# A change to a kernel

A Trainium2 kernel in raw Bass. Each change is traced through the code before it is run; then its result is given, and at the end why.

## The inputs

From the reference program:

~~~python
kernel_name = 'mk_perceiver_d1_seqx_r4_5a2f39'
~~~

The reference program's inputs, by name, type and shape:

~~~text
x: float32 [2, 256, 512]
ctx_2048: float32 [2, 4096, 512]
itok_BxS_0_1023: int32 [2, 256]
L0_xattn_W_kvc: float32 [512, 128]
L0_xattn_W_dq: float32 [512, 192]
L0_xattn_W_uq: float32 [192, 2048]
L0_xattn_W_qr: float32 [192, 1024]
L0_xattn_W_uk: float32 [128, 2048]
L0_xattn_W_kr: float32 [128, 64]
L0_xattn_W_uv: float32 [128, 2048]
L0_xattn_W_o: float32 [2048, 512]
L0_attn_Wq: float32 [512, 1024]
L0_attn_Wk: float32 [512, 512]
L0_attn_Wv: float32 [512, 512]
L0_attn_Wo: float32 [1024, 512]
L0_ffn_w_gate: float32 [1408, 512]
L0_ffn_w_up: float32 [1408, 512]
L0_ffn_w_down: float32 [512, 1408]
L0_ffn_up_reorder_index: int32 [512]
L0_ffn_down_reorder_index: int32 [1408]
~~~

## The kernel

This version passes the check below. Parts that the changes do not touch are left out, as marked.

~~~python
from contextlib import ExitStack, contextmanager
import numpy as np
import concourse.bass as bass
from concourse import mybir
F32 = mybir.dt.float32
BF16 = mybir.dt.bfloat16
I32 = mybir.dt.int32
U32 = mybir.dt.uint32
ALU = mybir.AluOpType
ACT = mybir.ActivationFunctionType
AX = mybir.AxisListType
P = 128
B, S, D = 2, 256, 512
LK = 4096
NT = B * S // P
TPB = S // P
DC = D // P
H, HD, KVC, QC, R = 16, 128, 128, 192, 64
QLO, QHI = P, QC - P
LOOKBACK = 8
WIN = LOOKBACK + 1
GQ = P // H
NG = P // GQ
GK = WIN * GQ
GN = 96
XSCALE = 1.0 / float(np.sqrt(np.float32(HD + R)))
NEG = -1e30
NH, NKV, AD = 16, 8, 64
REP = NH // NKV
SOFTCAP = 50.0
ASCALE = 256.0 ** -0.5
VW = 96
FI = 1408
FT = FI // NT
FCH = [(0, 128), (128, 128), (256, 96)]
NFC = NT * len(FCH)
FP8_MAX = 448.0
EPS = 1e-5
class Line:
    def __init__(self, name, sem, step):
        self.name, self.sem, self.step, self.n, self.base = name, sem, step, 0, 0
class Mark:
    def __init__(self, line, n, path):
        self.line, self.n, self.path = line, n, path
class Counter:
    def __init__(self, nc, es, plan):
        self.nc, self.es, self.plan = nc, es, plan
        self.new = {"K": {}, "opened": {}}
        self.lines, self.gates, self.stack, self.iters = {}, [], [], {}
        self.seen = {}
        self.eng = {"PE": nc.tensor, "ACT": nc.scalar, "DVE": nc.vector, "POOL": nc.gpsimd, "SP": nc.sync}
        self.spare = es.enter_context(nc.semaphore("s_spare"))
        for e in ("PE", "ACT", "DVE", "POOL"):
            self.line(e, 1)
    def line(self, name, step, software=False):
        assert not self.stack, "a line has to be made outside of the loops"
        ln = Line(name, self.es.enter_context(self.nc.semaphore("s_" + name)), step)
        self.lines[name] = ln
        off = 0 if software else max([k.get(name, 0) for k in self.plan["K"].values()] + [0])
        if off:
            self.nc.sync.sem_inc(ln.sem, off)
        ln.base = off
        return ln
    @property
    def path(self):
        return tuple(x[0] for x in self.stack)
    def done(self, line, ins, *gates):
        ln = self.lines[line]
        ins.then_inc(ln.sem, ln.step)
        ln.n += ln.step
        m = Mark(ln, ln.n, self.path)
        for g in gates:
            g.opened[-1][line] = m
        return m
    def wait(self, engs, *gates):
        for e in engs.split():
            for g in gates:
                for d in range(len(g.opened) - 1, -1, -1):
                    for m in g.opened[d].values():
                        self.wait_mark(e, m)
                    if g.opened[d]:
                        break
                    if d > 0:
                        for m in self.plan["opened"].get(self.stack[d - 1][0], {}).get(g.name, {}).values():
                            self.wait_mark(e, m, prev=True)
    def wait_mark(self, eng, mark, prev=False):
        key = (eng, mark.line.name, mark.path, prev)
        if self.seen.get(key, -1) >= mark.n:
            return
        self.seen[key] = mark.n
        ln = self.lines[mark.line.name]
        v = mark.n + ln.base
        active = {x[0]: x[1] for x in self.stack}
        expr = None
        for lp in mark.path:
            k = self.plan["K"].get(lp, {}).get(mark.line.name, 0)
            if lp in active:
                if k:
                    expr = active[lp] * k if expr is None else expr + active[lp] * k
            else:
                v += (self.iters[lp] - 1) * k
        if prev:
            v -= self.plan["K"].get(mark.path[-1], {}).get(mark.line.name, 0)
        self.eng[eng].wait_ge(ln.sem, v if expr is None else expr + v)
        if eng == "SP":
            self.hold(eng)
    def hold(self, *engs):
        for e in engs:
            self.eng[e].sem_inc(self.spare, 1)
    @contextmanager
    def loop(self, name, n):
# ... lines 112 to 114 left out
        with self.nc.Fori(0, n) as i:
            self.iters[name] = n
            self.stack.append((name, i))
            self.seen = {}
            for g in self.gates:
                g.opened.append({})
            yield i
            self.new["opened"][name] = {}
            for g in self.gates:
                inner = g.opened.pop()
                if inner:
# ... lines 126 to 135 left out
class Gate:
    def __init__(self, c, name):
        self.name = name
        self.opened = [{} for _ in range(len(c.stack) + 1)]
        c.gates.append(self)
class Buf:
    def __init__(self, c, name, t):
        self.c, self.name, self.t = c, name, t
        self.full, self.free = Gate(c, name + " full"), Gate(c, name + " free")
    def __getitem__(self, k):
        return self.t[k]
class Ring:
    def __init__(self, bufs):
        self.bufs, self.i, self.depth = bufs, 0, None
    def take(self):
        c = self.bufs[0].c
        if self.depth != c.path:
            self.depth, self.i = c.path, 0
        b = self.bufs[self.i % len(self.bufs)]
        self.i += 1
        return b
def build(nc, a, out, plan):
    with ExitStack() as es:
        c = Counter(nc, es, plan)
        T, A, V, G, SP = nc.tensor, nc.scalar, nc.vector, nc.gpsimd, nc.sync
        def sb(name, shape, dt=F32, scope=None):
            return Buf(c, name, (scope or es).enter_context(nc.sbuf_tensor(name, shape, dt)))
        banks = Ring([Buf(c, f"ps{i}", es.enter_context(nc.psum_tensor(f"ps{i}", [P, 512], F32))) for i in range(7)])
        psO = Buf(c, "psO", es.enter_context(nc.psum_tensor("psO", [P, 512], F32)))
        def dma_line(buf, software=False):
            ln = "d_" + buf.name
            if ln not in c.lines:
                c.line(ln, 16, software)
            return ln
        def load(buf, dst, src, eng="SP"):
            ln = dma_line(buf)
            h = c.eng[eng]
            with nc.allow_non_contiguous_dma(reason="strided weight or index layouts"):
                return c.done(ln, h.dma_start(dst, src), buf.full)
        wait, done = c.wait, c.done
        turn = [0]
        def evac(dst, dst_ap, bank, bank_ap, eng=None):
            if eng is None:
                eng = ("ACT", "DVE")[turn[0] % 2]
                turn[0] += 1
            wait(eng, bank.full)
            if eng == "ACT":
                ins = A.activation(dst_ap, bank_ap, ACT.Copy)
            else:
                ins = V.tensor_copy(dst_ap, bank_ap)
            return done(eng, ins, dst.full, bank.free)
        ident = sb("ident", [P, P])
        x1 = sb("x1", [P, NT * D])
        tab = sb("tab", [P, NT * P])
        half = sb("half", [P, 1])
        hN = sb("hN", [P, D])
        hT = sb("hT", [P, D])
        st = sb("st", [P, 12])
# ... lines 194 to 196 left out
        done("POOL", G.memset(half[:], -0.5), half.full)
        def layer_norm(xin, st=st, hN=hN):
            wait("DVE", x1.full)
            wait("POOL", half.full)
            wait("DVE", st.free)
            done("DVE", V.bn_stats(st[:, 0:6], xin), st.full)
            wait("DVE", st.full)
            c.hold("DVE")
            done("DVE", V.bn_aggr(st[:, 6:8], st[:, 0:6]), st.full)
            wait("DVE", st.full)
            done("DVE", V.tensor_scalar(st[:, 8:9], st[:, 7:8], EPS, None, ALU.add), st.full)
            wait("POOL", st.full)
            done("POOL", G.tensor_tensor(st[:, 9:10], st[:, 8:9], half[:], ALU.pow), st.full)
            wait("DVE", hN.free)
            wait("DVE", st.full)
            done("DVE", V.tensor_scalar(hN[:], xin, st[:, 6:7], st[:, 9:10], ALU.subtract, ALU.mult), hN.full, st.free, x1.free)
        def transpose_h():
            ps = banks.take()
            wait("PE", ps.free)
            wait("PE", hN.full)
            wait("PE", ident.full)
            for k in range(DC):
                ins = T.transpose(ps[:, k * P:(k + 1) * P], hN[:, k * P:(k + 1) * P], ident[:])
            done("PE", ins, ps.full, hN.free)
            wait("ACT", hT.free)
            evac(hT, hT[:], ps, ps[:], "ACT")
        def matmuls(parts, *gates):
            for o, terms in parts:
                for n, (l, rh) in enumerate(terms):
                    ins = T.matmul(o, l, rh, start=n == 0, stop=n == len(terms) - 1)
            return done("PE", ins, *gates)
        def rope(ps, heads, cs, sn, ra, rb, dst, dst_ap):
            hf = AD // 2
# ... lines 230 to 235 left out
            wait("DVE", rb.free)
            done("DVE", V.tensor_tensor(av, xv, cs.unsqueeze(1).to_broadcast([P, heads, AD]), ALU.mult), ra.full)
            for d0, s0 in ((0, hf), (hf, 0)):
                m = done("DVE", V.tensor_tensor(bv[:, :, d0:d0 + hf], xv[:, :, s0:s0 + hf],
                                              sn[:, d0:d0 + hf].unsqueeze(1).to_broadcast([P, heads, hf]), ALU.mult), rb.full, ps.free)
            wait("POOL", ra.full)
            wait("POOL", rb.full)
# ... lines 243 to 245 left out
        with ExitStack() as xs:
            xsb = lambda n, s, d=F32: sb(n, s, d, xs)
            g_lo = xsb("g_lo", [P, H * KVC])
            g_hi = xsb("g_hi", [P, H * KVC])
# ... lines 250 to 256 left out
            rt = xsb("rt", [P, WIN * 2 * R])
            segi = xsb("segi", [P, NT], I32)
            seg = xsb("seg", [P, NT + 1])
            beg = xsb("beg", [P, NT + 1])
            upos = xsb("upos", [P, NT])
            idxc = xsb("idxc", [P, 1], I32)
            idxr = xsb("idxr", [P, 1], I32)
            bstart = xsb("bstart", [P, NT + 1])
            pat = xsb("pat", [P, 2 * GK])
# ... lines 266 to 274 left out
            done("DVE", V.tensor_copy(seg[:, 0:NT], segi[:]), seg.full)
            wait("DVE", seg.full)
            done("DVE", V.tensor_copy(seg[:, NT:NT + 1], seg[:, 0:1]), seg.full)
            wait("DVE", seg.full)
            done("DVE", V.tensor_scalar(beg[:], seg[:], -float(LOOKBACK), 0.0, ALU.add, ALU.max), beg.full)
            wait("DVE", beg.full)
            done("DVE", V.tensor_scalar(beg[:], beg[:], float(LK - WIN), None, ALU.min), beg.full)
            wait("DVE", beg.full)
            done("DVE", V.tensor_tensor(upos[:], seg[:, 0:NT], beg[:, 0:NT], ALU.subtract), upos.full)
            def gather(t):
# ... lines 285 to 287 left out
                done("DVE", V.tensor_tensor(idxc[:], beg[:, bass.ds(t, 1)], bstart[:, bass.ds(t, 1)], ALU.add), idxc.full)
                done("DVE", V.tensor_copy(idxr[:], beg[:, bass.ds(t, 1)]), idxr.full)
                for buf, idx, src in ((cg, idxc, a["ctx"].rearrange("b s d -> (b s) d")), (rt, idxr, a["ktab"])):
                    ln = dma_line(buf, software=True)
                    wait("POOL", buf.free)
                    wait("POOL", idx.full)
                    c.hold("POOL")
                    done(ln, G.indirect_dma_start(buf[:], None, src, bass.IndirectOffsetOnAxis(ap=idx[:, 0:1], axis=0)),
                         buf.full, idx.free)
            gather(0)
# ... lines 298 to 309 left out
            done("DVE", V.tensor_copy(eg[:].rearrange("p (q h) -> p q h", h=H),
                                    ident[:].unsqueeze(2).to_broadcast([P, P, H])), eg.full)
            with ExitStack() as hs:
                HU = 4
# ... lines 314 to 321 left out
                with c.loop("heads", H // HU) as hi:
                    for s in range(HU):
                        w = sets[s]
                        col = hi * (HU * HD) + s * HD
                        for k, src in (("uq_lo", a["W_uq"][0:QLO, bass.ds(col, HD)]),
                                       ("uq_hi", a["W_uq"][QLO:QC, bass.ds(col, HD)]),
                                       ("uk", a["W_uk"][:, bass.ds(col, HD)]),
                                       ("uv", a["W_uv"][:, bass.ds(col, HD)]),
                                       ("wo", a["W_o"][bass.ds(col, HD), :])):
                            wait("SP", w[k].free)
                            load(w[k], w[k][:], src)
                        ps = banks.take()
                        wait("PE", ps.free)
# ... lines 335 to 379 left out
            def by_hq(buf, h0, n):
                return buf[:].rearrange("p (q h) -> p h q", h=H)[:, h0:h0 + n, :]
            with c.loop("tiles", NT) as ti:
                xin = x1[:, bass.ds(ti * D, D)]
# ... lines 384 to 387 left out
                uc = upos[:, bass.ds(ti, 1)]
                done("DVE", V.tensor_scalar(mtmp[:, 0:GK], pat[:, GK:], uc, NEG, ALU.is_gt, ALU.mult), mtmp.full)
                done("DVE", V.tensor_scalar(mtmp[:, GK:], pat[:, GK:], uc, -float(LOOKBACK), ALU.subtract, ALU.is_lt), mtmp.full)
                wait("DVE", mtmp.full)
                m1 = done("DVE", V.scalar_tensor_tensor(mtmp[:, GK:], mtmp[:, GK:], NEG, mtmp[:, 0:GK], ALU.mult, ALU.add), mtmp.full)
                wait("DVE", mtmp.full)
                done("DVE", V.tensor_tensor(msk[:, 0:GK], mtmp[:, GK:], pat[:, 0:GK], ALU.add), msk.full, mtmp.free)
                wait("PE", cg.full)
                wait("ACT DVE", kc.free)
                for s in range(WIN // 3):
# ... lines 398 to 412 left out
                    matmuls([(ps[:, 0:3 * P], [(wkvc[:, k * KVC:(k + 1) * KVC], cb[:, k * 3 * P:(k + 1) * 3 * P])
                                                   for k in range(DC)])], ps.full, cb.free)
                    src = ps[:, 0:3 * P].rearrange("p (j g q) -> p j g q", j=3, g=NG)
                    dst = kc[:, 0:NG * GK].rearrange("p (g j q) -> p j g q", g=NG, j=WIN)[:, 3 * s:3 * s + 3]
                    evac(kc, dst, ps, src, "DVE")
                wait("PE", rt.full)
                wait("ACT DVE", rtT.free)
# ... lines 420 to 462 left out
                for s in range(WIN // 3):
# ... lines 464 to 467 left out
                    done("DVE", V.tensor_tensor(kr[:, s * 3 * P:(s + 1) * 3 * P], ps[:, 0:3 * P],
                                              rtT[:, s * 3 * P:(s + 1) * 3 * P], ALU.mult), kr.full, ps.free, rtT.free)
                wait("ACT DVE", qr.free)
                wait("PE", qn.full)
# ... lines 472 to 483 left out
                def scores(n):
# ... lines 485 to 491 left out
                    p, s = pr.take(), sm.take()
                    sv = ps[:, 0:4 * GN].rearrange("p (g k) -> p g k", g=4)[:, :, 0:GK]
                    pv = p[:].rearrange("p (g k) -> p g k", g=4)
                    wait("DVE", ps.full)
                    wait("DVE", s.free)
                    wait("DVE", p.free)
                    done("DVE", V.tensor_reduce(s[:, 0:4], sv, AX.X, ALU.max), s.full)
                    wait("DVE", s.full)
                    done("DVE", V.tensor_tensor(pv, sv, s[:, 0:4].unsqueeze(2).to_broadcast([P, 4, GK]), ALU.subtract), p.full, ps.free)
                    wait("ACT", p.full)
                    done("ACT", A.activation(p[:], p[:], ACT.Exp, scale=XSCALE), p.full)
                    wait("DVE", p.full)
                    done("DVE", V.tensor_reduce(s[:, 4:8], pv, AX.X, ALU.add), s.full)
# ... lines 505 to 507 left out
                    wait("POOL", p.full)
                    done("POOL", G.tensor_tensor(pv, pv, s[:, 8:12].unsqueeze(2).to_broadcast([P, 4, GK]), ALU.mult), p.full, s.free)
                    return p
                def values(n, p):
                    ps = banks.take()
# ... lines 513 to 522 left out
                    wait("PE", q.full)
                    matmuls([(ps[:, i * P:(i + 1) * P], [(kn[:, (4 * n + i) * P:(4 * n + i + 1) * P],
                                                              q[:, i * P:(i + 1) * P])]) for i in range(4)], ps.full, q.free, kn.free)
                    evac(oc, oc[:, n * 512:(n + 1) * 512], ps, ps[:])
                def key_rows(n):
                    ps = banks.take()
                    wait("PE", ps.free)
                    for i in range(4):
                        g = 4 * n + i
                        ins = T.transpose(ps[0:GK, i * P:(i + 1) * P], kc[:, g * GK:(g + 1) * GK], ident[:])
                    done("PE", ins, ps.full, kc.free)
                    evac(kn, kn[0:GK, n * 512:(n + 1) * 512], ps, ps[0:GK, :])
                wait("ACT DVE", oc.free)
                wait("ACT DVE", kn.free)
                p0 = scores(0)
                key_rows(0)
                p1 = scores(1)
                key_rows(1)
                key_rows(2)
                wait("PE", kn.full)
                values(0, p0)
                p2 = scores(2)
                key_rows(3)
                wait("PE", kn.full)
                values(1, p1)
                p3 = scores(3)
                values(2, p2)
                values(3, p3)
                wait("PE", psO.free)
                wait("PE", oc.full)
                wait("PE", vo.full)
                ov = oc[:].rearrange("p (q h) -> p h q", h=H)
                matmuls([(psO[:], [(ov[:, h, :], vo[:, h * D:(h + 1) * D]) for h in range(H)])], psO.full, oc.free)
                wait("DVE", psO.full)
                done("DVE", V.tensor_tensor(xin, psO[:], xin, ALU.add), x1.full, psO.free)
        for e in ("PE", "ACT", "DVE", "POOL", "SP"):
            for o in ("PE", "ACT", "DVE", "POOL", "d_cg", "d_rt"):
                c.wait_mark(e, Mark(c.lines[o], c.lines[o].n, ()))
        qwg = sb("qwg", [P, DC * FI], BF16)
        qwu = sb("qwu", [P, DC * FI], BF16)
        qwd = sb("qwd", [P, NFC * D], BF16)
        wsg = sb("wsg", [P, FI])
        wsu = sb("wsu", [P, FI])
        wsd = sb("wsd", [P, D])
        identb = sb("identb", [P, P], BF16)
        ones = sb("ones", [P, P])
        done("DVE", V.tensor_copy(identb[:], ident[:]), identb.full)
        done("POOL", G.memset(ones[:], 1.0), ones.full)
        zeroed = done("POOL", G.memset(qwd[:], 0.0), qwd.full)
        def quant_scale(src, src_ap, segs, y, y_ap, s, *gates):
            rows = src_ap.shape[0]
            sv = src_ap.rearrange("p (s n) -> p s n", s=segs)
            yv = y_ap.rearrange("p (s n) -> p s n", s=segs)
            top, mul, inv, sc = (s[0:rows, i * 2:i * 2 + segs] for i in range(4))
            wait("DVE", src.full, s.free)
            done("DVE", V.tensor_reduce(top, sv, AX.X, ALU.max, apply_absolute_value=True), s.full)
            wait("DVE", s.full)
            done("DVE", V.reciprocal(inv, top), s.full)
            wait("DVE", s.full)
            done("DVE", V.tensor_scalar(mul, inv, FP8_MAX, None, ALU.mult), s.full)
            scaled = done("DVE", V.tensor_scalar(sc, top, 1.0 / FP8_MAX, None, ALU.mult), s.full)
            wait("ACT", src.full, s.full, y.free)
            for i in range(segs):
                done("ACT", A.activation(yv[:, i], sv[:, i], ACT.Copy, scale=mul[:, i:i + 1]), y.full, src.free, s.free, *gates)
            return sc
        def quant_magic(y, y_ap, m, m_ap):
            wait("DVE", y.full, m.free)
            done("DVE", V.tensor_scalar(m_ap.bitcast(U32), y_ap.bitcast(U32), 0x7F800000, 0x00400000,
                                        ALU.bitwise_and, ALU.bitwise_or), m.full)
            wait("DVE", m.full)
            done("DVE", V.tensor_scalar(m_ap, m_ap, 1.5 * 2.0 ** -6, 2.0 ** 20, ALU.max, ALU.mult), m.full)
            wait("POOL", m.full, y.full)
            done("POOL", G.tensor_tensor(y_ap, y_ap, m_ap, ALU.add), y.full)
        def quant_out(y, y_ap, m, m_ap, dst, dst_ap):
            wait("DVE", y.full, m.full, dst.free)
            done("DVE", V.tensor_tensor(dst_ap, y_ap, m_ap, ALU.subtract), dst.full, y.free, m.free)
        def diagonal(s, scale_ap, rows, dg):
            wait("DVE", dg.free, s.full, ident.full)
            done("DVE", V.tensor_scalar(dg[0:rows, 0:rows], ident[0:rows, 0:rows], scale_ap, None, ALU.mult), dg.full, s.free)
        def spread(dg, rows, dst, dst_ap):
            ps = banks.take()
            wait("PE", ps.free, dg.full, ones.full)
            matmuls([(ps[:, 0:rows], [(ones[0:rows, :], dg[0:rows, 0:rows])])], ps.full, dg.free)
            evac(dst, dst_ap, ps, ps[:, 0:rows], "ACT")
        with ExitStack() as ss:
            ssb = lambda n, s, d=F32: sb(n, s, d, ss)
            wk, wv = ssb("wk", [P, DC * NKV * AD]), ssb("wv", [P, DC * NKV * AD])
            wao = ssb("wao", [P, 8 * D])
            sn = ssb("sn", [P, NH * 2 * AD])
            kn2 = ssb("kn2", [P, NKV * P])
            sa, sbb = ssb("sa", [P, 512]), ssb("sbb", [P, 512])
            qT = ssb("qT", [P, NH * S])
            kT = ssb("kT", [P, NKV * S])
            v1 = ssb("v1", [P, TPB * NKV * VW])
            px = Ring([ssb(f"px{i}", [P, 3 * REP * P]) for i in range(2)])
            tri = ssb("tri", [P, P])
            rden = Ring([ssb(f"rden{i}", [P, 2 * REP]) for i in range(2)])
            yn = ssb("yn", [P, TPB * NH * AD])
            yT = ssb("yT", [P, NH * AD])
            wr = [ssb(f"wr{i}", [P, FI]) for i in range(4)]
            wm = ssb("wm", [P, FI])
            wsc = [ssb(f"wsc{i}", [P, 8]) for i in range(3)]
            di = [ssb(f"di{i}", [P, 1], I32) for i in range(3)]
            wb = ssb("wb", [P, FI], BF16)
            dgs = [ssb(f"dg{i}", [P, P]) for i in range(2)]
            for buf in di:
                dma_line(buf)
            for buf in wr:
                if buf is wr[len(FCH)]:
                    c.line("d_" + buf.name, 16)
                else:
                    c.line("g_" + buf.name, 16, software=True)
            load(wk, wk[:].rearrange("p (k n) -> p k n", k=DC), a["Wk"].rearrange("(k p) n -> p k n", p=P))
            load(wv, wv[:].rearrange("p (k n) -> p k n", k=DC), a["Wv"].rearrange("(k p) n -> p k n", p=P))
            load(wao, wao[:].rearrange("p (k n) -> p k n", k=8), a["Wo"].rearrange("(k p) n -> p k n", p=P))
            load(tri, tri[:], a["tri"])
            v1v = v1[:].rearrange("p (x w) -> p x w", w=VW)
            done("DVE", V.memset(v1v[:, :, AD:AD + 1], 1.0), v1.full)
            vz = done("DVE", V.memset(v1v[:, :, AD + 1:], 0.0), v1.full)
            for e in ("PE", "ACT", "DVE"):
                c.wait_mark(e, vz)
                c.wait_mark(e, zeroed)
            NPC = TPB * (len(FCH) + 1)
            def piece(b, p):
                ti, s = b * TPB + p // (len(FCH) + 1), p % (len(FCH) + 1)
                o, n = FCH[s] if s < len(FCH) else (None, P)
                return ti, o, n, wr[p % 4], wm, wsc[p % 3]
            def fetch_index(b, p):
                ti, o, n, _, _, _ = piece(b, p)
                if o is not None:
                    d = di[p % 3]
                    wait("SP", d.free)
                    load(d, d[0:n, :], a["d_idx"].rearrange("(n o) -> n o", o=1)[bass.ds(ti * FT + o, n), :])
            def fetch(b, p):
                ti, o, n, w, _, _ = piece(b, p)
                if o is None:
                    wait("SP", w.free)
                    done("d_" + w.name, SP.dma_start(w[:], a["w_down"][bass.ds(ti * P, P), :]), w.full)
                    return
                d = di[p % 3]
                wait("POOL", w.free, d.full)
                for i, src in enumerate((a["w_gate"], a["w_up"])):
                    c.hold("POOL")
                    done("g_" + w.name, G.indirect_dma_start(w[0:n, i * D:(i + 1) * D], None, src,
                                                             bass.IndirectOffsetOnAxis(ap=d[0:n, 0:1], axis=0)), w.full)
            def piece_scale(b, p):
                _, o, n, w, _, s = piece(b, p)
                ap = w[:] if o is None else w[0:n, 0:2 * D]
                quant_scale(w, ap, 1 if o is None else 2, w, ap, s, *([] if o is None else [di[p % 3].free]))
            def piece_magic(b, p):
                _, o, n, w, m, _ = piece(b, p)
                e = FI if o is None else 2 * D
                quant_magic(w, w[0:n, 0:e], m, m[0:n, 0:e])
            def piece_out(b, p):
                _, o, n, w, m, s = piece(b, p)
                e = FI if o is None else 2 * D
                quant_out(w, w[0:n, 0:e], m, m[0:n, 0:e], wb, wb[0:n, 0:e])
                for i in range(1 if o is None else 2):
                    diagonal(s, s[0:n, 6 + i:7 + i], n, dgs[i])
            def piece_transpose(b, p):
                ti, o, n, _, _, s = piece(b, p)
                if o is None:
                    spread(dgs[0], P, wsd, wsd[:, bass.ds(ti * P, P)])
                    wait("PE", wb.full, identb.full)
                    for i in range(NT):
                        ps = banks.take()
                        wait("PE", ps.free)
                        pb = ps[:].bitcast(BF16)
                        for k, (o, n) in enumerate(FCH):
                            ins = T.transpose(pb[0:n, k * P:(k + 1) * P], wb[:, i * FT + o:i * FT + o + n], identb[:])
                        done("PE", ins, ps.full, wb.free)
                        qv = qwd[:].rearrange("p (c o) -> p c o", o=D)
                        pv = pb[:, 0:3 * P].rearrange("p (s o) -> p s o", s=3)
                        evac(qwd, qv[:, 3 * i:3 * i + 2, bass.ds(ti * P, P)], ps, pv[:, 0:2, :], "ACT")
                        evac(qwd, qv[0:FCH[2][1], 3 * i + 2, bass.ds(ti * P, P)], ps, pv[0:FCH[2][1], 2, :], "ACT")
                    return
                for i, (qw, ws) in enumerate(((qwg, wsg), (qwu, wsu))):
                    spread(dgs[i], n, ws, ws[:, bass.ds(ti * FT + o, n)])
                    ps = banks.take()
                    wait("PE", ps.free, wb.full, identb.full)
                    pb = ps[:].bitcast(BF16)
                    for k in range(DC):
                        ins = T.transpose(pb[:, k * P:k * P + n], wb[0:n, i * D + k * P:i * D + (k + 1) * P], identb[0:n, 0:n])
                    done("PE", ins, ps.full, wb.free)
                    evac(qw, qw[:].rearrange("p (k m) -> p k m", k=DC)[:, :, bass.ds(ti * FT + o, n)], ps,
                         pb[:, 0:DC * P].rearrange("p (k m) -> p k m", k=DC)[:, :, 0:n], "ACT")
            with c.loop("batches", B) as b:
                def slot(k, before=lambda: None):
                    if 0 <= k - 3 < NPC:
                        piece_transpose(b, k - 3)
                    before()
                    if 0 <= k - 2 < NPC:
                        piece_out(b, k - 2)
                    if 0 <= k - 1 < NPC:
                        piece_magic(b, k - 1)
                    if k < NPC:
                        piece_scale(b, k)
                    if k + 2 < NPC:
                        fetch(b, k + 2)
                    if k + 3 < NPC:
                        fetch_index(b, k + 3)
                def project(t, between):
                    ti = b * TPB + t
                    cos, sin = tab[:, bass.ds(ti * P, AD)], tab[:, bass.ds(ti * P + AD, AD)]
                    wait("PE", hT.full, wq.full, wk.full, wv.full)
                    wait("POOL", sn.free)
                    for n in range(2):
                        ps = banks.take()
                        wait("PE", ps.free)
                        matmuls([(ps[:], [(hT[:, k * P:(k + 1) * P], wq[:, k * 1024 + n * 512:k * 1024 + (n + 1) * 512])
                                          for k in range(DC)])], ps.full, hT.free)
                        rope(ps, 8, cos, sin, sa, sbb, sn, sn[:, n * 1024:(n + 1) * 1024])
                    ps = banks.take()
                    wait("PE", ps.free)
                    matmuls([(ps[:], [(hT[:, k * P:(k + 1) * P], wk[:, k * 512:(k + 1) * 512]) for k in range(DC)])], ps.full, hT.free)
                    wait("DVE", ps.full, kn2.free)
                    kv = ps[:].rearrange("p (h d) -> p h d", h=NKV)
                    ko = kn2[:].rearrange("p (h d) -> p h d", h=NKV)
                    done("DVE", V.tensor_tensor(ko[:, :, 0:AD], kv, cos.unsqueeze(1).to_broadcast([P, NKV, AD]), ALU.mult), kn2.full)
                    for d0, s0 in ((0, AD // 2), (AD // 2, 0)):
                        done("DVE", V.tensor_tensor(ko[:, :, AD + d0:AD + d0 + AD // 2], kv[:, :, s0:s0 + AD // 2],
                                                    sin[:, d0:d0 + AD // 2].unsqueeze(1).to_broadcast([P, NKV, AD // 2]), ALU.mult), kn2.full, ps.free)
                    ps = banks.take()
                    wait("PE", ps.free)
                    matmuls([(ps[:], [(hT[:, k * P:(k + 1) * P], wv[:, k * 512:(k + 1) * 512]) for k in range(DC)])], ps.full, hT.free)
                    evac(v1, v1[:, t * (NKV * VW):(t + 1) * (NKV * VW)].rearrange("p (h w) -> p h w", w=VW)[:, :, 0:AD], ps,
                         ps[:].rearrange("p (h d) -> p h d", h=NKV), "ACT")
                    between()
                    for src, dst, quads in ((kn2, kT, 2), (sn, qT, 4)):
                        wait("PE", src.full)
                        for n in range(quads):
                            ps = banks.take()
                            wait("PE", ps.free)
                            for i in range(4):
                                ins = T.transpose(ps[:, i * P:(i + 1) * P], src[:, (4 * n + i) * P:(4 * n + i + 1) * P], ident[:])
                            done("PE", ins, ps.full, src.free)
                            evac(dst, dst[:].rearrange("p (h s) -> p h s", s=S)[:, 4 * n:4 * n + 4, t * P:(t + 1) * P], ps,
                                 ps[:].rearrange("p (h q) -> p h q", h=4))
                for p in range(3):
                    fetch_index(b, p)
                fetch(b, 0)
                fetch(b, 1)
                wait("ACT DVE", qT.free, kT.free, v1.free)
                layer_norm(x1[:, bass.ds(b * (TPB * D), D)])
                transpose_h()
                def second_norm():
                    layer_norm(x1[:, bass.ds(b * (TPB * D) + D, D)])
                    transpose_h()
                project(0, second_norm)
                slot(0)
                project(1, lambda: None)
                slot(1)
                wait("PE", qT.full)
# ... lines 776 to 778 left out
                def att_scores(kh):
# ... lines 780 to 798 left out
                    for d in (d0, d1):
                        done("POOL", G.tensor_tensor(d, d, tri[:].unsqueeze(1).to_broadcast([P, REP, P]), ALU.mult), x.full)
                    return x
                def att_values(kh, x):
                    y = banks.take()
# ... lines 804 to 813 left out
                    wait("DVE", rd.free)
                    yv = y[:, 0:2 * REP * VW].rearrange("p (t r w) -> p t r w", t=TPB, w=VW)
                    done("DVE", V.reciprocal(rd[:], y[:, AD:AD + (2 * REP - 1) * VW + 1:VW]), rd.full)
                    wait("DVE", rd.full)
                    done("DVE", V.tensor_tensor(
                        yn[:].rearrange("p (t r w) -> p t r w", t=TPB, w=AD)[:, :, kh * REP:(kh + 1) * REP, :], yv[:, :, :, 0:AD],
                        rd[:].rearrange("p (t r) -> p t r", t=TPB).unsqueeze(3).to_broadcast([P, TPB, REP, AD]), ALU.mult), yn.full, y.free, rd.free)
                xs_ = {0: att_scores(0)}
                for kh in range(NKV):
                    def step(kh=kh):
                        if kh + 1 < NKV:
                            xs_[kh + 1] = att_scores(kh + 1)
                        att_values(kh, xs_[kh])
                    slot(TPB + kh, step)
                slot(TPB + NKV)
                assert TPB + NKV - 3 >= NPC - 1
                wait("PE", yn.full)
                wait("PE", wao.full)
                for qt in range(TPB):
                    wait("ACT DVE", yT.free)
                    for n in range(2):
                        ps = banks.take()
                        wait("PE", ps.free)
                        for i in range(4):
                            o = qt * NH * AD + (4 * n + i) * P
                            ins = T.transpose(ps[:, i * P:(i + 1) * P], yn[:, o:o + P], ident[:])
                        done("PE", ins, ps.full, yn.free)
                        evac(yT, yT[:, n * 512:(n + 1) * 512], ps, ps[:])
                    wait("PE", psO.free)
                    wait("PE", yT.full)
                    matmuls([(psO[:], [(yT[:, k * P:(k + 1) * P], wao[:, k * D:(k + 1) * D]) for k in range(8)])], psO.full, yT.free)
                    xo = x1[:, bass.ds(b * (TPB * D) + qt * D, D)]
                    wait("DVE", psO.full)
                    done("DVE", V.tensor_tensor(xo, psO[:], xo, ALU.add), x1.full, psO.free)
        for e in ("PE", "ACT", "DVE", "POOL", "SP"):
            for o in ("PE", "ACT", "DVE", "POOL"):
                c.wait_mark(e, Mark(c.lines[o], c.lines[o].n, ()))
        TU = 2
        tiles = [dict(
            st=sb(f"st_{u}", [P, 12]), hN=sb(f"hN_{u}", [P, D]), xq=sb(f"xq_{u}", [P, D], BF16),
            xm=sb(f"xm_{u}", [P, D]), xs=sb(f"xs_{u}", [P, 8]), xqT=sb(f"xqT_{u}", [P, D], BF16),
            g=[sb(f"g{i}_{u}", [P, FT]) for i in range(NT)], t=[sb(f"t{i}_{u}", [P, FT]) for i in range(NT)],
            tops=sb(f"tops_{u}", [P, NT]), ts=sb(f"ts_{u}", [P, 4]),
            tq=[sb(f"tq{i}_{u}", [P, FT], BF16) for i in range(NT)],
            tqT=[sb(f"tqT{i}_{u}", [P, len(FCH) * P], BF16) for i in range(NT)],
            ot=sb(f"ot_{u}", [P, D])) for u in range(TU)]
        for tile in tiles:
            c.line("d_" + tile["ot"].name, 16)
            for b_ in tile["tqT"]:
                zeroed = done("POOL", G.memset(b_[:], 0.0), b_.full)
        for e in ("ACT", "DVE"):
            c.wait_mark(e, zeroed)
        wait("DVE", x1.full)
        def ffn(ti, w):
            xin = x1[:, bass.ds(ti * D, D)]
            hN, xq, xm, xs, xqT, ts, ot = (w[k] for k in ("hN", "xq", "xm", "xs", "xqT", "ts", "ot"))
            layer_norm(xin, w["st"], hN)
            yield
            quant_scale(hN, hN[:], 1, hN, hN[:], xs)
            yield
            quant_magic(hN, hN[:], xm, xm[:])
            yield
            quant_out(hN, hN[:], xm, xm[:], xq, xq[:])
            ps = banks.take()
            wait("PE", ps.free, xq.full, identb.full)
            pb = ps[:].bitcast(BF16)
            for k in range(DC):
                ins = T.transpose(pb[:, k * P:(k + 1) * P], xq[:, k * P:(k + 1) * P], identb[:])
            done("PE", ins, ps.full, xq.free)
            wait("ACT", xqT.free)
            evac(xqT, xqT[:], ps, pb[:, 0:D], "ACT")
            yield
            wait("PE", xqT.full, qwg.full, qwu.full)
            for i, (g, t) in enumerate(zip(w["g"], w["t"])):
                o = i * FT
                pg, pu = banks.take(), banks.take()
                for ps, qw in ((pg, qwg), (pu, qwu)):
                    wait("PE", ps.free)
                    matmuls([(ps[:, 0:FT], [(xqT[:, k * P:(k + 1) * P], qw[:, k * FI + o:k * FI + o + FT]) for k in range(DC)])],
                            ps.full, xqT.free)
                wait("ACT", pg.full, xs.full, g.free)
                done("ACT", A.activation(g[:], pg[:, 0:FT], ACT.Copy, scale=xs[:, 6:7]), g.full, pg.free, xs.free)
                wait("DVE", pu.full, wsu.full, xs.full, t.free)
                done("DVE", V.scalar_tensor_tensor(t[:], pu[:, 0:FT], xs[:, 6:7], wsu[:, o:o + FT], ALU.mult, ALU.mult),
                     t.full, pu.free, xs.free)
                wait("POOL", g.full, wsg.full)
                done("POOL", G.tensor_tensor(g[:], g[:], wsg[:, o:o + FT], ALU.mult), g.full)
            yield
            tops = w["tops"]
            wait("DVE", tops.free)
            for i, (g, t) in enumerate(zip(w["g"], w["t"])):
                wait("ACT", g.full)
                done("ACT", A.activation(g[:], g[:], ACT.Silu), g.full)
                wait("DVE", g.full, t.full)
                done("DVE", V.tensor_tensor(t[:], t[:], g[:], ALU.mult), t.full, g.free)
                wait("DVE", t.full)
                done("DVE", V.tensor_reduce(tops[:, i:i + 1], t[:], AX.X, ALU.max, apply_absolute_value=True), tops.full)
            yield
            wait("DVE", tops.full, ts.free)
            done("DVE", V.tensor_reduce(ts[:, 0:1], tops[:], AX.X, ALU.max), ts.full, tops.free)
            wait("DVE", ts.full)
            done("DVE", V.reciprocal(ts[:, 3:4], ts[:, 0:1]), ts.full)
            wait("DVE", ts.full)
            done("DVE", V.tensor_scalar(ts[:, 1:2], ts[:, 3:4], FP8_MAX, None, ALU.mult), ts.full)
            done("DVE", V.tensor_scalar(ts[:, 2:3], ts[:, 0:1], 1.0 / FP8_MAX, None, ALU.mult), ts.full)
            for t in w["t"]:
                wait("ACT", ts.full, t.full)
                done("ACT", A.activation(t[:], t[:], ACT.Copy, scale=ts[:, 1:2]), t.full, ts.free)
# ... lines 922 to 941 left out
            wait("DVE", psO.full, ts.full, wsd.full, ot.free)
            done("DVE", V.scalar_tensor_tensor(ot[:], psO[:], ts[:, 2:3], wsd[:], ALU.mult, ALU.mult), ot.full, psO.free, ts.free)
            wait("POOL", ot.full)
            done("POOL", G.tensor_tensor(ot[:], ot[:], xin, ALU.add), ot.full)
# ... lines 946 to 951 left out
        for tile in tiles:
            ln = c.lines["d_" + tile["ot"].name]
            c.wait_mark("SP", Mark(ln, ln.n, ()))
        return c.new
def constants():
    f = np.float32
    half = R // 2
    inv = (1.0 / 10000.0 ** (np.arange(half, dtype=np.float64) / half)).astype(f)
    ang = (np.arange(LK, dtype=f)[:, None] * inv).astype(f)
    cos, sin = np.cos(ang), np.sin(ang)
    ktab = np.concatenate([cos, cos, -sin, sin], axis=1).astype(f)
    q = np.arange(P)
    own = np.where((np.arange(GK)[None, :] % GQ) == (q[:, None] % GQ), 0.0, NEG)
    place = np.broadcast_to(np.arange(GK) // GQ, (P, GK))
    tiles = np.minimum(np.arange(NT + 1), NT) % NT
    return {
        "eye": np.eye(P, dtype=f),
        "tri": np.triu(np.ones((P, P), f)),
# ... lines 970 to 974 left out
NAMES = {
# ... lines 976 to 982 left out
def kernel(**inputs):
# ... lines 984 to 987 left out
    def program(plan):
        nc = bacc.Bacc("TRN2", target_bir_lowering=False, num_devices=1)
        a = {k[3:]: nc.dram_tensor(k, v.shape, mybir.dt.from_np(v.dtype), kind="ExternalInput").ap()
             for k, v in arrays.items()}
        out = nc.dram_tensor("out_0", (B, S, D), F32, kind="ExternalOutput").ap()
        return nc, build(nc, a, out, plan)
    _, plan = program({"K": {}, "opened": {}})
    nc, _ = program(plan)
    r = run(nc, [arrays], core_ids=[0])
    return r.results[0]["out_0"]
~~~

## The check

Each version is built for the chip and then run in the instruction-level simulator with its race detector on. The run must end, and the outputs must be finite and agree with the reference within bounds. A version can fail by a data race, a semaphore race, a deadlock, NaN or inf, wrong values, a read of memory that it has not written, or a refusal by the build. The simulator fills memory that was never written with NaN and refuses most reads of bytes that still belong to an earlier tile.

## Change 1, to the kernel above

~~~diff
--- before.py
+++ after.py
@@ -569,10 +569,9 @@
         done("DVE", V.tensor_copy(identb[:], ident[:]), identb.full)
         done("POOL", G.memset(ones[:], 1.0), ones.full)
         zeroed = done("POOL", G.memset(qwd[:], 0.0), qwd.full)
-        def quant_scale(src, src_ap, segs, y, y_ap, s, *gates):
+        def quant_top(src, src_ap, segs, s):
             rows = src_ap.shape[0]
             sv = src_ap.rearrange("p (s n) -> p s n", s=segs)
-            yv = y_ap.rearrange("p (s n) -> p s n", s=segs)
             top, mul, inv, sc = (s[0:rows, i * 2:i * 2 + segs] for i in range(4))
             wait("DVE", src.full, s.free)
             done("DVE", V.tensor_reduce(top, sv, AX.X, ALU.max, apply_absolute_value=True), s.full)
@@ -580,11 +579,15 @@
             done("DVE", V.reciprocal(inv, top), s.full)
             wait("DVE", s.full)
             done("DVE", V.tensor_scalar(mul, inv, FP8_MAX, None, ALU.mult), s.full)
-            scaled = done("DVE", V.tensor_scalar(sc, top, 1.0 / FP8_MAX, None, ALU.mult), s.full)
+            done("DVE", V.tensor_scalar(sc, top, 1.0 / FP8_MAX, None, ALU.mult), s.full)
+        def quant_scale(src, src_ap, segs, y, y_ap, s, *gates):
+            rows = src_ap.shape[0]
+            sv = src_ap.rearrange("p (s n) -> p s n", s=segs)
+            yv = y_ap.rearrange("p (s n) -> p s n", s=segs)
+            mul = s[0:rows, 2:2 + segs]
             wait("ACT", src.full, s.full, y.free)
             for i in range(segs):
                 done("ACT", A.activation(yv[:, i], sv[:, i], ACT.Copy, scale=mul[:, i:i + 1]), y.full, src.free, s.free, *gates)
-            return sc
         def quant_magic(y, y_ap, m, m_ap):
             wait("DVE", y.full, m.free)
             done("DVE", V.tensor_scalar(m_ap.bitcast(U32), y_ap.bitcast(U32), 0x7F800000, 0x00400000,
@@ -622,7 +625,7 @@
             wr = [ssb(f"wr{i}", [P, FI]) for i in range(4)]
             wm = ssb("wm", [P, FI])
             wsc = [ssb(f"wsc{i}", [P, 8]) for i in range(3)]
-            di = [ssb(f"di{i}", [P, 1], I32) for i in range(3)]
+            di = [ssb(f"di{i}", [P, 1], I32) for i in range(4)]
             wb = ssb("wb", [P, FI], BF16)
             dgs = [ssb(f"dg{i}", [P, P]) for i in range(2)]
             for buf in di:
@@ -650,7 +653,7 @@
             def fetch_index(b, p):
                 ti, o, n, _, _, _ = piece(b, p)
                 if o is not None:
-                    d = di[p % 3]
+                    d = di[p % 4]
                     wait("SP", d.free)
                     load(d, d[0:n, :], a["d_idx"].rearrange("(n o) -> n o", o=1)[bass.ds(ti * FT + o, n), :])
             def fetch(b, p):
@@ -659,16 +662,19 @@
                     wait("SP", w.free)
                     done("d_" + w.name, SP.dma_start(w[:], a["w_down"][bass.ds(ti * P, P), :]), w.full)
                     return
-                d = di[p % 3]
+                d = di[p % 4]
                 wait("POOL", w.free, d.full)
                 for i, src in enumerate((a["w_gate"], a["w_up"])):
                     c.hold("POOL")
                     done("g_" + w.name, G.indirect_dma_start(w[0:n, i * D:(i + 1) * D], None, src,
                                                              bass.IndirectOffsetOnAxis(ap=d[0:n, 0:1], axis=0)), w.full)
+            def piece_top(b, p):
+                _, o, n, w, _, s = piece(b, p)
+                quant_top(w, w[:] if o is None else w[0:n, 0:2 * D], 1 if o is None else 2, s)
             def piece_scale(b, p):
                 _, o, n, w, _, s = piece(b, p)
                 ap = w[:] if o is None else w[0:n, 0:2 * D]
-                quant_scale(w, ap, 1 if o is None else 2, w, ap, s, *([] if o is None else [di[p % 3].free]))
+                quant_scale(w, ap, 1 if o is None else 2, w, ap, s, *([] if o is None else [di[p % 4].free]))
             def piece_magic(b, p):
                 _, o, n, w, m, _ = piece(b, p)
                 e = FI if o is None else 2 * D
@@ -711,12 +717,14 @@
                     if 0 <= k - 3 < NPC:
                         piece_transpose(b, k - 3)
                     before()
+                    if 0 <= k - 1 < NPC:
+                        piece_scale(b, k - 1)
                     if 0 <= k - 2 < NPC:
                         piece_out(b, k - 2)
+                    if k < NPC:
+                        piece_top(b, k)
                     if 0 <= k - 1 < NPC:
                         piece_magic(b, k - 1)
-                    if k < NPC:
-                        piece_scale(b, k)
                     if k + 2 < NPC:
                         fetch(b, k + 2)
                     if k + 3 < NPC:
@@ -869,6 +877,7 @@
             hN, xq, xm, xs, xqT, ts, ot = (w[k] for k in ("hN", "xq", "xm", "xs", "xqT", "ts", "ot"))
             layer_norm(xin, w["st"], hN)
             yield
+            quant_top(hN, hN[:], 1, xs)
             quant_scale(hN, hN[:], 1, hN, hN[:], xs)
             yield
             quant_magic(hN, hN[:], xm, xm[:])
~~~

### Trace

1. The diff, hunk by hunk.
   - `quant_scale` splits. `quant_top(src, src_ap, segs, s)` keeps the DVE work: the reduce, reciprocal, `mul` and `sc`. `quant_scale` keeps the ACT copies, recomputes `mul = s[0:rows, 2:2 + segs]` and returns nothing.
   - `di` grows from 3 to 4 buffers of `[P, 1]` I32. The `dma_line` loop over `di` therefore makes one more semaphore.
   - `fetch_index`, `fetch` and the `di[...].free` gate in `piece_scale` index `p % 4`.
   - `piece_top` is new and calls `quant_top` on the piece's `wr` and `wsc`.
   - `slot(k)` becomes transpose(k-3), before, scale(k-1), out(k-2), top(k), magic(k-1), fetch(k+2), fetch_index(k+3).
   - `ffn` calls `quant_top(hN, hN[:], 1, xs)` before `quant_scale`.

2. Columns and names after the split. The old tuple used `s[0:rows, i*2:i*2+segs]`: top at 0, mul at 2, inv at 4, sc at 6. The new `mul` slice starts at 2, and `diagonal` reads `6 + i`. The columns agree for segs 1 and 2. The printed callers, `piece_scale` and `ffn`, discard the return value. Part of `ffn` is left out, and no printed line uses a returned `sc`. `scaled` was not read on any printed line.

3. Does ACT scale a piece before its multiplier exists, or overwrite `w` while DVE still reduces it? `quant_top` issues four DVE instructions, each with `done("DVE", ..., s.full)`. The gate keeps the last mark, the one on `sc`. `quant_scale` has `wait("ACT", src.full, s.full, y.free)`. That wait needs DVE's count to include all four, so the reduce has read `w` and `mul` is written. Inside `quant_top` the waits on `s.full` before the reciprocal and before `mul` remain. `sc` reads only `top`, completed two waits earlier. Both operations are ordered.

4. `slot` by hand, with NPC = 8.
   - Slot 0: top(0), fetch(2), and fetch_index(3), which does nothing because piece 3 has `o is None`.
   - Slot 1: scale(0), top(1), magic(0), fetch(3), fetch_index(4).
   - Slot 2: scale(1), out(0), top(2), magic(1), fetch(4), fetch_index(5).
   - Slot 5: transpose(2), scale(4), out(3), top(5), magic(4), fetch(7).
   - Slot 8: transpose(5), scale(7), out(6), magic(7).
   - Slot 9: transpose(6), out(7). Slot 10: transpose(7).

   The calls run to `slot(TPB + NKV)`, slot 10, so every piece goes through all stages in the order top, scale, magic, out, transpose.

5. Is `wsc[p % 3]` still deep enough now that scale is a slot later? top(3) in slot 3 writes `wsc[0]`. Its users for piece 0 are ACT scale(0) in slot 1 and the DVE diagonals of out(0) in slot 2; both put marks on `s.free`. `quant_top` waits `s.free`, which at that point holds ACT's scale(0) and DVE's diagonal. transpose(0) in slot 3 reads `dgs`, not `wsc`. In the next batch, top(0) finds an empty inner dict and waits on the plan's previous-iteration marks, those of piece 6 for `wsc[0]`. Three buffers suffice.

6. `wr[p % 4]`. fetch(4) in slot 2 refills `wr[0]`. Its uses by piece 0: DVE reduce in slot 0, ACT scale in slot 1, magic in slot 1, out(0) in slot 2 before the fetch. POOL waits `w.free`, holding ACT's mark and out(0)'s DVE mark. The reduce carries no `w.free` mark of its own, but out(0) is later on the DVE count, so its mark includes it. The POOL add is covered as well, since out waits `y.full`. For `wr[3]`, SP waits the same gate before `w_down` is loaded. At slot 5, fetch(7) comes after out(3).

7. `wm` is single. magic(k-1) waits `m.free`, set by out(k-2), which still comes earlier in the same slot. In slot 2 out(0) reads `wm`, then magic(1) overwrites it. out(0) also waits `m.full` and `y.full`, whose marks at that moment belong to magic(0). The moved top(k) between them touches only `wr[k % 4]` and `wsc[k % 3]`, different buffers from those of k-1 and k-2.

8. `di[p % 4]`: can the index be overwritten while a gather still reads it? The free mark comes from ACT's scale(p), now in slot p+1. fetch_index(p+4) also falls in slot p+1, and scale is emitted first: scale(0) then fetch_index(4) in slot 1, scale(2) then fetch_index(6) in slot 3. SP waits `d.free`. ACT's scale waited `w.full` with the `g_` line's mark after both gathers, 32 increments, so both have landed; the Trainium skill's DMA page says only the full count means all data landed. With three buffers fetch_index(4) would have needed piece 1's scale, hence the fourth. In the second batch fetch_index(0) waits the previous mark of scale(4).

9. `di[3]` would serve pieces 3 and 7, which have no indices, so nothing writes or reads it. Its line `d_di3` gets no increment and no wait; `off` is 0, so no `sem_inc`. The loop's left-out lines handle counts per line, and printed lines such as `d_wk` already have none inside the batches loop.

10. Does the new order make a cycle? Slot k's ACT scale(k-1) waits for top(k-1) from slot k-1. DVE magic(k-1) waits for ACT scale(k-1), emitted earlier in the same slot. POOL's add waits for that magic. top(k) waits `g_` or `d_` of piece k, fetched in slot k-2. Every mark waited on belongs to an instruction emitted earlier, or to the previous iteration, so engines consuming queues in order always advance. For `wb` and `dgs`, transpose(k-3) still precedes out(k-2).

11. Space, in bytes per partition. The ss scope: wk, wv, wao 32768; sn, kn2, sa, sbb 16384; qT, kT 24576; v1, px 12288; tri, rden 544; yn, yT 12288; wr, wm 28160; wsc, di 112; wb, dgs 3840: 130960. The FFN weights, scales, identb and ones add 48896. Printed outer buffers add 14900, and `wq`, whose declaration is not printed, adds 16384 if it is fp32 of 4096 columns. The sum is 211140 against about 212,800. The change itself adds 4 bytes, or one small padded unit, against about 1,700 of margin; unseen declarations may alter the total, but nothing shown makes this growth exceed the limit.

12. `ffn`. `quant_top` waits `src.full, s.free` on DVE, and `quant_scale` then waits on ACT as before. The instruction sequence is the former one. Operands are the same SBUF views on the same engines, so no new legality question arises.

13. No fault was found. The riskiest new access is fetch_index(p+4) overwriting `di[p % 4]` one slot after the old position of scale; it is closed by `wait("SP", d.free)` with scale(p) emitted earlier in the slot. Next is the ACT in-place scaling after the DVE reduce, closed by the wait on `s.full`. The forecast is a pass; the remaining risk lies in the left-out loop code and the space total.

Verdict before the run: it passes the check (chance of passing: 93 in 100).

### Result

The version passed the check.

## Why change 1 passed

A near version failed with a data race:

~~~text
RaceCondition: Single-core race (core 0)
WRITE(di1) without proper synchronization with prior op WRITE(di1) that updates s_d_di1 to 48, but this WRITE only waited on s_d_di1 >= 0. Both are SDMA packets (numbered per (queue, engine) ring, over the whole run, in the order their producers registered them): prior is packets on HWDGE queue of SP (qSPDynamicHW) engines 0,1,2,3,4,5,6,7,8,9,10,11,12,13,14,15 (#99 on engine 0); current is packets on HWDGE queue of SP (qSPDynamicHW) engines 0,1,2,3,4,5,6,7,8,9,10,11,12,13,14,15 (#102 on engine 0): same ring (engine 0), but no packet from #99 up to (not including) #102 carries DMB or WB, and a  [cut]
[cut]
~~~

From that version to this one:

~~~diff
--- before.py
+++ after.py
@@ -626,5 +626,5 @@
             wm = ssb("wm", [P, FI])
             wsc = [ssb(f"wsc{i}", [P, 8]) for i in range(3)]
-            di = [ssb(f"di{i}", [P, 1], I32) for i in range(3)]
+            di = [ssb(f"di{i}", [P, 1], I32) for i in range(4)]
             wb = ssb("wb", [P, FI], BF16)
             dgs = [ssb(f"dg{i}", [P, P]) for i in range(2)]
@@ -654,5 +654,5 @@
                 ti, o, n, _, _, _ = piece(b, p)
                 if o is not None:
-                    d = di[p % 3]
+                    d = di[p % 4]
                     wait("SP", d.free)
                     load(d, d[0:n, :], a["d_idx"].rearrange("(n o) -> n o", o=1)[bass.ds(ti * FT + o, n), :])
@@ -663,5 +663,5 @@
                     done("d_" + w.name, SP.dma_start(w[:], a["w_down"][bass.ds(ti * P, P), :]), w.full)
                     return
-                d = di[p % 3]
+                d = di[p % 4]
                 wait("POOL", w.free, d.full)
                 for i, src in enumerate((a["w_gate"], a["w_up"])):
@@ -675,5 +675,5 @@
                 _, o, n, w, _, s = piece(b, p)
                 ap = w[:] if o is None else w[0:n, 0:2 * D]
-                quant_scale(w, ap, 1 if o is None else 2, w, ap, s, *([] if o is None else [di[p % 3].free]))
+                quant_scale(w, ap, 1 if o is None else 2, w, ap, s, *([] if o is None else [di[p % 4].free]))
             def piece_magic(b, p):
                 _, o, n, w, m, _ = piece(b, p)
~~~

The change moves ACT's `piece_scale` of piece p from slot p to slot p+1, and that copy gives up the index buffer through `di[p % 4].free`. The weak place is `wait("SP", d.free)` in `fetch_index`: it can only wait on marks already emitted.

With four buffers, slot 1 emits `piece_scale(0)` and then `fetch_index(4)`, which refills `di[0]`. The wait finds that mark. The copy itself waited on `w.full` after both gathers, so the index load and its readers are finished.

With three buffers, `fetch_index(4)` in slot 1 takes `di[1]`, whose release by `piece_scale(1)` comes only in slot 2. The gate has nothing opened in this iteration, so `wait` falls back to the previous iteration's marks on ACT's line; `prev` takes one iteration's count off the target, so in the first batch this wait asks for nothing that the batch itself does. The message agrees: the WRITE of di1 "only waited on s_d_di1 >= 0". Two loads of 16 per batch give a base of 32, so the prior write reaching 48 is likely piece 1's load in batch 0, and the current one piece 4's.

Rule, from the message and the skill's DMA page alike: sharing a ring does not order two DMAs' writes; a completion wait does. Before the change, `piece_scale(k)` preceded `fetch_index(k + 3)` in the same slot, so three buffers sufficed.

The trace in hindsight. Step 8 decided it: it put scale(0) before fetch_index(4) in slot 1, and said that with three buffers the refill "would have needed piece 1's scale". That is the near version's fault. The step did not spell out that the gate then falls back to earlier marks.

Steps 5 to 7 recount correctly for `wsc`, `wr` and `wm`, and the sum of 211140 bytes in step 11 holds on its stated assumption.

Step 11 rested on the unprinted `wq` declaration, and steps 9 and 13 left the loop's hidden lines open. The pass settles that the build accepts the space and the unused `d_di3` line in the simulator; a chip was not run.

To carry over. When a pipelined stage that releases a buffer moves a slot later, check that the refill's wait still follows that release in emission order for every buffer index; here a gate with no mark yet in the iteration falls back to the previous iteration's marks.
